# Per-tile edge counting in the neighbour aggregation: vector-engine one-hot tree sum replaced by per-slot matmuls on the tensor engine

A Trainium2 kernel in raw Bass, reviewed for correctness before it was run.

## The reference

~~~python
import numpy as np
import jax
import jax.numpy as jnp
def _softmax(x, axis=-1):
    return jax.nn.softmax(x, axis=axis)
def _gelu(x):
    return jax.nn.gelu(x, approximate=True)
def _silu(x):
    return jax.nn.silu(x)
def _sigmoid(x):
    return jax.nn.sigmoid(x)
def _layernorm(x, axis=-1, eps=1e-05):
    m = jnp.mean(x, axis=axis, keepdims=True)
    v = jnp.var(x, axis=axis, keepdims=True)
    return (x - m) / jnp.sqrt(v + eps)
def _scatter_add(tgt, idx, src, axis=0):
    return tgt.at[idx].add(src)
def _segment_sum(src, seg, n):
    return jax.ops.segment_sum(src, seg, n)
kernel_name = 'mk_gps_d1_gnn_r8_8b9cd9'
def setup_inputs(seed: int=0):
    np.random.seed(seed)
    _w = jnp.asarray
    def _rec_inputs():
        import jax
        import jax.numpy as jnp
        _gk = jax.random.key(seed)
        x = -8.776e-05 + 1 * jax.random.normal(jax.random.fold_in(_gk, 1), (6250, 512), jnp.float32)
        src = jax.random.randint(jax.random.fold_in(_gk, 2), (100000,), 0, 6250, jnp.int32)
        dst = jax.random.randint(jax.random.fold_in(_gk, 3), (100000,), 0, 6250, jnp.int32)
        _o = jnp.argsort(dst, stable=True)
        src = src[_o]
        dst = dst[_o]
        return (x, src, dst)
    x, src, dst = _rec_inputs()
    def _L0_gnn_setup():
        import jax, jax.numpy as jnp
        import numpy as np
        N_NODES = 1250
        N_EDGES = 20000
        IN_DIM = 512
        OUT_DIM = 512
        LN_EPS = 1e-05
        key = jax.random.key(seed)
        k_x, k_src, k_ws, k_wn = jax.random.split(key, 4)
        x = jax.random.normal(k_x, (N_NODES, IN_DIM), dtype=jnp.float32)
        edge_src = jax.random.randint(k_src, (N_EDGES,), 0, N_NODES, dtype=jnp.int32)
        edge_dst = jnp.repeat(jnp.arange(N_NODES, dtype=jnp.int32), N_EDGES // N_NODES)
        deg = jnp.full((N_NODES,), float(N_EDGES // N_NODES), dtype=jnp.float32)
        scale = 1.0 / np.sqrt(IN_DIM)
        W_self = jax.random.normal(k_ws, (OUT_DIM, IN_DIM), dtype=jnp.float32) * scale
        W_neigh = jax.random.normal(k_wn, (OUT_DIM, IN_DIM), dtype=jnp.float32) * scale
        bias = jnp.zeros((OUT_DIM,), dtype=jnp.float32)
        gamma = jnp.ones((OUT_DIM,), dtype=jnp.float32)
        beta = jnp.zeros((OUT_DIM,), dtype=jnp.float32)
        return {'x': x, 'edge_src': edge_src, 'edge_dst': edge_dst, 'deg': deg, 'W_self': W_self, 'W_neigh': W_neigh, 'bias': bias, 'gamma': gamma, 'beta': beta}
    _L0_gnn_all = _L0_gnn_setup()
    _L0_gnn_in = {k: v for k, v in _L0_gnn_all.items() if k in ('W_self', 'W_neigh', 'bias', 'gamma', 'beta')}
    del _L0_gnn_all
    def _L0_mix_setup():
        import jax, jax.numpy as jnp
        import numpy as np
        HEADS = 8
        DIM_HEAD = 64
        DIM = 512
        INNER = HEADS * DIM_HEAD
        SCALE = DIM_HEAD ** (-0.5)
        def _feature_map(t):
            return jax.nn.elu(t) + 1.0
        key = jax.random.key(seed)
        k1, k2, k3, k4 = jax.random.split(key, 4)
        b, n = (8, 512)
        x = jax.random.normal(k1, (b, n, DIM), dtype=jnp.float32)
        w_qkv = jax.random.normal(k2, (INNER * 3, DIM), dtype=jnp.float32) * DIM ** (-0.5)
        w_out = jax.random.normal(k3, (DIM, INNER), dtype=jnp.float32) * INNER ** (-0.5)
        b_out = jax.random.normal(k4, (DIM,), dtype=jnp.float32) * 0.01
        return {'x': x, 'w_qkv': w_qkv, 'w_out': w_out, 'b_out': b_out}
    _L0_mix_all = _L0_mix_setup()
    _L0_mix_in = {k: v for k, v in _L0_mix_all.items() if k in ('w_qkv', 'w_out', 'b_out')}
    del _L0_mix_all
    def _L0_ffn_setup():
        import jax, jax.numpy as jnp
        import numpy as np
        B, S, D, F, E, NS, K = (2, 256, 512, 256, 8, 2, 2)
        key = jax.random.key(seed)
        ks = jax.random.split(key, 6)
        scale = 0.02
        def p(k, shape):
            return jax.random.normal(k, shape, jnp.float32) * scale
        return {'x': jax.random.normal(ks[0], (B, S, D), jnp.float32), 'gate_w': p(ks[1], (E, D)), 'gate_b': jnp.zeros((E,), jnp.float32), 'sw1': p(ks[2], (NS, F, D)), 'sb1': jnp.zeros((NS, F), jnp.float32), 'sw2': p(ks[3], (NS, D, F)), 'sb2': jnp.zeros((NS, D), jnp.float32), 'rw1': p(ks[4], (E, F, D)), 'rb1': jnp.zeros((E, F), jnp.float32), 'rw2': p(ks[5], (E, D, F)), 'rb2': jnp.zeros((E, D), jnp.float32)}
    _L0_ffn_all = _L0_ffn_setup()
    _L0_ffn_in = {k: v for k, v in _L0_ffn_all.items() if k in ('gate_w', 'gate_b', 'sw1', 'sb1', 'sw2', 'sb2', 'rw1', 'rb1', 'rw2', 'rb2')}
    del _L0_ffn_all
    return {'x': x, 'src': src, 'dst': dst, 'L0_gnn_W_self': _L0_gnn_in['W_self'], 'L0_gnn_W_neigh': _L0_gnn_in['W_neigh'], 'L0_gnn_bias': _L0_gnn_in['bias'], 'L0_gnn_gamma': _L0_gnn_in['gamma'], 'L0_gnn_beta': _L0_gnn_in['beta'], 'L0_mix_w_qkv': _L0_mix_in['w_qkv'], 'L0_mix_w_out': _L0_mix_in['w_out'], 'L0_mix_b_out': _L0_mix_in['b_out'], 'L0_ffn_gate_w': _L0_ffn_in['gate_w'], 'L0_ffn_gate_b': _L0_ffn_in['gate_b'], 'L0_ffn_sw1': _L0_ffn_in['sw1'], 'L0_ffn_sb1': _L0_ffn_in['sb1'], 'L0_ffn_sw2': _L0_ffn_in['sw2'], 'L0_ffn_sb2': _L0_ffn_in['sb2'], 'L0_ffn_rw1': _L0_ffn_in['rw1'], 'L0_ffn_rb1': _L0_ffn_in['rb1'], 'L0_ffn_rw2': _L0_ffn_in['rw2'], 'L0_ffn_rb2': _L0_ffn_in['rb2']}
def reference(x, src, dst, L0_gnn_W_self, L0_gnn_W_neigh, L0_gnn_bias, L0_gnn_gamma, L0_gnn_beta, L0_mix_w_qkv, L0_mix_w_out, L0_mix_b_out, L0_ffn_gate_w, L0_ffn_gate_b, L0_ffn_sw1, L0_ffn_sb1, L0_ffn_sw2, L0_ffn_sb2, L0_ffn_rw1, L0_ffn_rb1, L0_ffn_rw2, L0_ffn_rb2):
    import jax
    import jax.numpy as jnp
    def _L0_gnn_ref(x, edge_src, edge_dst, deg, W_self, W_neigh, bias, gamma, beta):
        import jax, jax.numpy as jnp
        import numpy as np
        N_NODES = 1250
        N_EDGES = 20000
        IN_DIM = 512
        OUT_DIM = 512
        LN_EPS = 1e-05
        n = x.shape[0]
        h_self = jnp.einsum('nd,od->no', x, W_self)
        neigh_sum = jax.ops.segment_sum(x[edge_src], edge_dst, num_segments=n)
        neigh_mean = neigh_sum / jnp.maximum(deg, 1.0)[:, None]
        h_neigh = jnp.einsum('nd,od->no', neigh_mean, W_neigh)
        h = h_self + h_neigh + bias
        mu = jnp.mean(h, axis=-1, keepdims=True)
        var = jnp.mean(jnp.square(h - mu), axis=-1, keepdims=True)
        h = (h - mu) * jax.lax.rsqrt(var + LN_EPS)
        return h * gamma + beta
    def _L0_mix_ref(x, w_qkv, w_out, b_out):
        import jax, jax.numpy as jnp
        import numpy as np
        HEADS = 8
        DIM_HEAD = 64
        DIM = 512
        INNER = HEADS * DIM_HEAD
        SCALE = DIM_HEAD ** (-0.5)
        def _feature_map(t):
            return jax.nn.elu(t) + 1.0
        b, n, _ = x.shape
        h, d = (HEADS, DIM_HEAD)
        qkv = x @ w_qkv.T
        q, k, v = jnp.split(qkv, 3, axis=-1)
        reshape = lambda t: t.reshape(b, n, h, d).transpose(0, 2, 1, 3)
        q, k, v = (reshape(q), reshape(k), reshape(v))
        q = _feature_map(q * SCALE)
        k = _feature_map(k)
        k_cumsum = k.sum(axis=2)
        context = jnp.einsum('bhnd,bhne->bhde', k, v)
        out = jnp.einsum('bhnd,bhde->bhne', q, context)
        denom = jnp.einsum('bhnd,bhd->bhn', q, k_cumsum)[..., None] + 1e-08
        out = out / denom
        out = out.transpose(0, 2, 1, 3).reshape(b, n, h * d)
        return out @ w_out.T + b_out
    def _L0_ffn_ref(x, gate_w, gate_b, sw1, sb1, sw2, sb2, rw1, rb1, rw2, rb2):
        import jax, jax.numpy as jnp
        import numpy as np
        B, S, D, F, E, NS, K = (2, 256, 512, 256, 8, 2, 2)
        b, s, d = x.shape
        t = x.reshape(-1, d)
        T = t.shape[0]
        hs = jax.nn.gelu(jnp.einsum('td,nfd->ntf', t, sw1) + sb1[:, None, :], approximate=False)
        shared = jnp.einsum('ntf,ndf->td', hs, sw2) + sb2.sum(axis=0)
        logits = t @ gate_w.T + gate_b
        probs = jax.nn.softmax(logits, axis=-1)
        top_v, top_i = jax.lax.top_k(probs, K)
        cw = jnp.zeros_like(probs).at[jnp.arange(T)[:, None], top_i].add(top_v)
        hr = jax.nn.gelu(jnp.einsum('td,efd->etf', t, rw1) + rb1[:, None, :], approximate=False)
        oe = jnp.einsum('etf,edf->etd', hr, rw2) + rb2[:, None, :]
        routed = jnp.einsum('etd,te->td', oe, cw)
        return (shared + routed).reshape(b, s, d)
    deg = jnp.maximum(jax.ops.segment_sum(jnp.ones(dst.shape, jnp.float32), dst, num_segments=6250), 1.0)
    xn = _layernorm(x, axis=-1)
    x = x + _L0_gnn_ref(xn, src, dst, deg, L0_gnn_W_self, L0_gnn_W_neigh, L0_gnn_bias, L0_gnn_gamma, L0_gnn_beta) + _L0_mix_ref(xn[None], L0_mix_w_qkv, L0_mix_w_out, L0_mix_b_out)[0]
    x = x + _L0_ffn_ref(_layernorm(x, axis=-1)[None], L0_ffn_gate_w, L0_ffn_gate_b, L0_ffn_sw1, L0_ffn_sb1, L0_ffn_sw2, L0_ffn_sb2, L0_ffn_rw1, L0_ffn_rb1, L0_ffn_rw2, L0_ffn_rb2)[0]
    return x
_drawn_inputs = setup_inputs
def setup_inputs(seed=0):
    import zlib
    import numpy as np
    out = dict(_drawn_inputs(seed))
    spreads = {'L0_gnn_bias': (0.0, 0.1),
     'L0_gnn_gamma': (1.0, 0.2),
     'L0_gnn_beta': (0.0, 0.1),
     'L0_ffn_gate_b': (0.0, 0.69),
     'L0_ffn_sb1': (0.0, 0.421),
     'L0_ffn_sb2': (0.0, 0.1),
     'L0_ffn_rb1': (0.0, 0.8),
     'L0_ffn_rb2': (0.0, 0.406)}
    factors = {'L0_mix_w_qkv': 5.307,
     'L0_mix_w_out': 5.085,
     'L0_mix_b_out': 8.0,
     'L0_ffn_rw1': 3.57,
     'L0_ffn_rw2': 3.342}
    for name, (base, spread) in spreads.items():
        noise = np.random.default_rng([zlib.crc32(name.encode()), seed]).standard_normal(out[name].shape)
        drawn = base * np.exp(spread * noise) if base else spread * noise
        out[name] = jnp.asarray(drawn.astype(out[name].dtype))
    for name, factor in factors.items():
        out[name] = (out[name] * factor).astype(out[name].dtype)
    return out
~~~

## The kernel before

This version passed the check below.

Parts that the change does not touch are left out, as marked.

~~~python
from contextlib import ExitStack
import concourse.bass as bass
from concourse import mybir
ALU = mybir.AluOpType
ACT = mybir.ActivationFunctionType
AX_X = mybir.AxisListType.X
F32 = mybir.dt.float32
F16 = mybir.dt.float16
I32 = mybir.dt.int32
U32 = mybir.dt.uint32
RMAX = bass.bass_isa.ReduceOp.max
N, D = 6250, 512
E_EDGES = 100000
T = 125
NT = N // T
G = 2
NG = NT // G
GT = G * T
KC = D // 128
SLOTS = 17
SPAN = SLOTS * 128
EPAD = E_EDGES + SPAN
EP, EC = 125, E_EDGES // 125
NE, FE = 8, 256
NS = 2
FC = (NS + NE) * FE // 128
CH = 256
CAP = -(-N // CH) * CH
MINS = -(-2 * N // CH)
MAXS = 2 * N // CH + 2 * NE
T16 = T // 16 * 16
SPLIT = 9
NEWTON = 3
HID = (NS + NE) * FE
EPS = 1e-5
XS = 2048.0
QS = 16384.0
KVQ, SN, W1, W2, GW, HB, MH = range(7)
FFB = 4 * KC * FE
HELD = 4
OVER = NS + NE - HELD
PIECE = OVER * FFB // (NG - 1)
def gps_layer_kernel(nc, x, edges, dst_flat, w_kv, w_q, w_sn, w_out, w_gate, w_1, w_2, b_1, b_2, rows, gate_b, out):
    table = nc.dram_tensor("table", [N, 2 * D], F16).ap()
    xnt = nc.dram_tensor("xnt", [NG, 128, 2 * KC * GT], F16).ap()
    x2d = nc.dram_tensor("x2d", [NG, 128, G * D], F32).ap()
    table2 = nc.dram_tensor("table2", [N, 2 * D], F16).ap()
    x2t = nc.dram_tensor("x2t", [NG, 128, 2 * KC * GT], F16).ap()
    ffd = nc.dram_tensor("ffd", [128, OVER * FFB], F16).ap()
    slots = nc.dram_tensor("slots", [NE * CAP, 1], I32).ap()
    yd = nc.dram_tensor("yd", [MAXS * CH, D], F32).ap()
    with ExitStack() as ctx:
        def sb(name, shape, dt):
            return ctx.enter_context(nc.sbuf_tensor(name, shape, dt))
        names = """
            dst_in kvq_in sn_in ff_in0 ff_in1 small_in wout_in
            consts iota_set ident_set
            mx_done mx_all mx_scale w_conv_hi w_conv_lo ff_out ff_back
            edge_viol edge_cnt edge_sum edge_step sched_set
# ... lines 60 to 69 left out
            b2_in ix_in g_in ix_taken rows_landed ct_ps ct_act ct_dve ch_ps c_gelu c_hi c_lo cp_ps y_sb y_st
            sb2_sum dt_in0 dt_in1 dx_in0 dx_in1 yi_set yg_in0 yg_in1 d_f1 d_gelu d_hi d_lo d_f2 d_y d_res d_out0 d_out1
        """.split()
        sem = {n: ctx.enter_context(nc.semaphore(n)) for n in names}
        def pair(name):
            return [sem[name + "0"], sem[name + "1"]]
        Wsn = sb("Wsn", [128, 2, 8, D], F16)
        Wq = sb("Wq", [128, 2, KC, D], F16)
        Mh = sb("Mh", [128, 2, KC, D], F16)
        Wff = sb("Wff", [128, NS + NE, FFB], F16)
        over = Wff[:, HELD:].rearrange("p b n -> p (b n)")
        Wg = sb("Wg", [128, 2, KC, NE], F16)
        wgf = sb("wgf", [128, KC * NE], F32)
        b1 = sb("b1", [128, FC], F32)
        bias_bc = sb("bias_bc", [128, D], F32)
        gamma_bc = sb("gamma_bc", [128, D], F32)
        beta_bc = sb("beta_bc", [128, D], F32)
        gateb_bc = sb("gateb_bc", [128, NE], F32)
        ident = sb("ident", [128, 128], F32)
        blk = sb("blk", [128, 128], F32)
        ones = sb("ones", [128, 1], F32)
        ones16 = sb("ones16", [128, 1], F16)
        half = sb("half", [128, 1], F32)
        tiny = sb("tiny", [128, 1], F32)
        zeros16 = sb("zeros16", [1, D], F16)
        iota_i = sb("iota_i", [128, T], I32)
        iota_f = sb("iota_f", [128, T], F32)
        iota_e = sb("iota_e", [128, NE], F32)
        ebuf = [sb(f"ebuf{j}", [128, 2 * SLOTS], I32) for j in range(G)]
        ohs = sb("ohs", [128, SLOTS * T + SLOTS * T % 2], F16)
        ohc = [sb(f"ohc{j}", [128, T], F16) for j in range(G)]
        no_nodes = ohs[:, 0:2 * NE * CAP // 128].bitcast(I32)
        after = ohs[0:T, 0:2 * 3 * 2 * NT].bitcast(F32).rearrange("p (r n) -> p r n", r=3)
        row2 = ohs[0:T, 2 * 6 * NT:2 * 6 * NT + 2 * 64].bitcast(F32).rearrange("p (r n) -> p r n", r=4)
        mx = sb("mx", [128, 24], F32)
        mg = sb("mg", [128, 8], F32)
        ma = sb("ma", [128, 8], F32)
        mp = sb("mp", [128, 8], F32)
        sg = sb("sg", [128, 8], F32)
        si = sb("si", [128, 8], F32)
        sv = sb("sv", [128, 8], F32)
        S_KV, S_Q, S_H, S_W1, S_W2, S_G, S_ATT = range(7)
        ksum = sb("ksum", [128, KC], F32)
        kinv = sb("kinv", [128, KC], F32)
        sched = sb("sched", [1, NT + 2], I32)
        rounds = sb("rounds", [1, G, NG + 1], I32)
        st = sb("st", [T, 2, 6], F32)
        mv = sb("mv", [T, 2, 2], F32)
        vs = sb("vs", [T, 2, 1], F32)
        rs = sb("rs", [T, 2, 1], F32)
        dg = sb("dg", [T, 2, 2], F32)
        y0 = sb("y0", [T, 2], F32)
        gl = sb("gl", [T, 2, NE], F32)
        g8 = sb("g8", [T, 2, 8], F32)
        gi = sb("gi", [T, 2, 8], U32)
        gif = sb("gif", [T, 2, 2], F32)
        gs = sb("gs", [T, 2, 4], F32)
        ge = sb("ge", [T, 2, NE], F32)
        ew = sb("ew", [T, 2, 2], F32)
        choice = sb("choice", [T, 2, 2, NE], F32)
        chosen = sb("chosen", [T, 2, NE], F16)
        before = sb("before", [T, NE], F16)
        place = sb("place", [T, 2, NE], F32)
        placed = sb("placed", [T, 2, 2, NE], F32)
        posf = sb("posf", [T, 2, 2], F32)
        posi = sb("posi", [T, 2, 2], I32)
        tok = sb("tok", [T, 2], I32)
        eoff = sb("eoff", [128, NE], F32)
        wk = sb("wk", [T, NT, 2], F32)
        pos_all = sb("pos_all", [128, NT, 2], I32)
        pos = pos_all[0:T]
        yi = [sb(f"yi{b}", [128, 4], I32) for b in range(2)]
        wcur = [sb(f"wcur{b}", [T, 4], F32) for b in range(2)]
        tri16 = sb("tri16", [128, 128], F16)
        ident16 = sb("ident16", [128, 128], F16)
        ones16w = sb("ones16w", [128, 128], F16)
        idx = sb("idx", [128, 4], I32)
        sched2 = sb("sched2", [T, 16], I32)
        RING = SLOTS * 2 * D // 2
        region1 = sb("region1", [128, RING], F32)
        ring = [region1[:, :].bitcast(F16).rearrange("p (s n) -> p s n", s=SLOTS),
                over[:, 0:2 * RING].rearrange("p (s n) -> p s n", s=SLOTS)]
        oh = [held[:, 0:SLOTS * T].rearrange("p (s n) -> p s n", s=SLOTS)
              for held in (ohs, over[:, 2 * RING:2 * RING + SLOTS * T + SLOTS * T % 2])]
        halves = over[:, 2 * RING + SLOTS * T + SLOTS * T % 2 + 2:][:, 0:SLOTS // 2 * T].rearrange("p (s n) -> p s n", s=SLOTS // 2)
        at = [0]
        def carve(region, n, dt=F32, parts=128):
            words = n if dt == F32 else n // 2
            v = region[0:parts, at[0]:at[0] + words]
            at[0] += words
            assert at[0] <= region.shape[1]
            return v if dt == F32 else v.bitcast(dt)
        xa = [carve(region1, D, parts=T) for _ in range(2)]
        xn = [carve(region1, D, parts=T) for _ in range(2)]
        tab = [carve(region1, 2 * D, F16, T) for _ in range(2)]
        xT = carve(region1, 2 * KC * GT, F16).rearrange("p (s k n) -> p s k n", s=2, k=KC)
        ke = [carve(region1, D, parts=T) for _ in range(2)]
        kr = [carve(region1, D, parts=T) for _ in range(2)]
        kf = [carve(region1, D, parts=T) for _ in range(2)]
        vf = [carve(region1, D, parts=T) for _ in range(2)]
        kacc = carve(region1, D, parts=T)
        at[0] = 0
        tg = carve(region1, 2 * 2 * D, F16).rearrange("p (c n) -> p c n", c=2)
        tTc = carve(region1, 2 * KC * CH, F16).rearrange("p (s k n) -> p s k n", s=2, k=KC)
        gelc = carve(region1, 2 * CH).rearrange("p (c n) -> p c n", c=2)
        hTc = carve(region1, 2 * 2 * CH, F16).rearrange("p (s c n) -> p s c n", s=2, c=2)
        ysb = carve(region1, 2 * D).rearrange("p (c n) -> p c n", c=2)
        b2bc = carve(region1, NE * D).rearrange("p (e n) -> p e n", e=NE)
        at[0] = 0
        yr = [carve(region1, G * 2 * D).rearrange("p (j k n) -> p j k n", j=G, k=2) for _ in range(2)]
        res = [carve(region1, G * D).rearrange("p (j n) -> p j n", j=G) for _ in range(2)]
        region2 = sb("region2", [128, 11168], F32)
        at[0] = 0
        Wkv = carve(region2, 2 * KC * 2 * D, F16).rearrange("p (s k n) -> p s k n", s=2, k=KC)
        WoutT = carve(region2, KC * D).rearrange("p (k n) -> p k n", k=KC)
# ... lines 185 to 191 left out
        junk = carve(region2, EC)
        at[0] = 0
        d_i = carve(region2, EC).bitcast(I32)
        n_i = carve(region2, EC).bitcast(I32)
        at[0] = 0
        xg = carve(region2, G * D, parts=T).rearrange("p (j n) -> p j n", j=G)
        xTg = carve(region2, 2 * KC * GT, F16).rearrange("p (s k n) -> p s k n", s=2, k=KC)
# ... lines 199 to 209 left out
        mT = carve(region2, 2 * KC * GT, F16).rearrange("p (s k n) -> p s k n", s=2, k=KC)
        at[0] = 0
        tTd = [carve(region2, 2 * KC * GT, F16).rearrange("p (s k n) -> p s k n", s=2, k=KC) for _ in range(2)]
        geld = [carve(region2, 2 * GT).rearrange("p (c n) -> p c n", c=2) for _ in range(NS)]
# ... lines 214 to 216 left out
        bank = [ctx.enter_context(nc.psum_tensor(f"bank{b}", [128, 512], F32)) for b in range(8)]
# ... lines 218 to 239 left out
        FF = len(wlist)
# ... lines 241 to 245 left out
        NW = len(wlist)
        order = [FF, FF + 1, 0, FF + 2, FF + 3, 1, FF + 4, FF + 5, 2] + list(range(FF + 6, NW))
        wmm = nc.tensor.matmul
        def three(ps, xh, xl, wh, wl, first, last):
            wmm(ps, xh, wh, start=first, stop=False)
            wmm(ps, xh, wl, start=False, stop=False)
            return wmm(ps, xl, wh, start=False, stop=last)
        def past(i):
            return not isinstance(i, int) or i > 0
        def of(eng, value):
            return value if isinstance(value, int) else eng.to_reg(value)
        block = ctx.enter_context(nc.Block())
        @block.sync
        def _(sp):
# ... lines 260 to 263 left out
            sp.dma_start(gateb_bc[:], gate_b.partition_broadcast(128)).then_inc(sem["small_in"], 16)
            for r, t in enumerate((bias_bc, gamma_bc, beta_bc)):
                sp.dma_start(t[:], rows[r:r + 1, :].partition_broadcast(128)).then_inc(sem["small_in"], 16)
            for src, (held, _, _, loaded, _) in zip((w_kv, w_q, w_sn), wlist):
# ... lines 268 to 285 left out
            with sp.Fori(1, NG) as i:
                nodes(i)
                part = bass.ds((i - 1) * PIECE, PIECE)
                sp.dma_start(ffd[:, part], over[:, part]).then_inc(sem["ff_out"], 16)
            def edge_steps(g, j):
                t = 2 * g + j
# ... lines 292 to 347 left out
            for b in range(OVER):
                part = slice(b * FFB, (b + 1) * FFB)
                sp.dma_start(over[:, part], ffd[:, part]).then_inc(sem["ff_back"], 16)
            for e in range(NE):
                sp.dma_start(b2bc[:, e, :], b_2[e:e + 1, :].partition_broadcast(128)).then_inc(sem["b2_in"], 16)
# ... lines 353 to 378 left out
            for k in range(NS):
                sp.dma_start(sb2[:, k, :], b_2[NE + k:NE + k + 1, :].partition_broadcast(T)).then_inc(sem["b2_in"], 16)
            def load_turned(i, b, used=True):
                if used:
                    sp.wait_ge(sem["d_f1"], 2 * i - 2)
                sp.dma_start(tTd[b].rearrange("p s k n -> p (s k n)"), x2t[bass.ds(i, 1), :, :].rearrange("a p n -> (a p) n")).then_inc(pair("dt_in")[b], 16)
            def load_x2(i, b, used=True):
                if used:
                    sp.wait_ge(sem["d_res"], 2 * i - 2)
# ... lines 388 to 400 left out
        def _(pool):
# ... lines 402 to 453 left out
            def gathers(g, j):
                lo = pool.value_load(rounds[0:1, j, bass.ds(g, 1)], min_val=0, max_val=4000)
                hi = pool.value_load(rounds[0:1, j, bass.ds(g + 1, 1)], min_val=1, max_val=4000)
                with pool.Fori(lo, hi) as r:
                    edges_in, rows_free = pool.to_reg((r + 1) * 16), pool.to_reg(r + 1)
                    pool.wait_ge(sem["consts"], 1)
                    pool.wait_ge(pair("e_in")[j], edges_in)
                    pool.wait_ge(pair("agg_half")[j], rows_free)
                    for s in range(SPLIT):
# ... lines 463 to 465 left out
                        ).then_inc(pair("gathered_a")[j], 16)
                    pool.wait_ge(sem["consts"], 1)
                    pool.wait_ge(pair("agg_ps")[j], rows_free)
                    for s in range(SPLIT, SLOTS):
# ... lines 470 to 473 left out
            def dispatch(i):
                placed_in = of(pool, GATE_STEPS * i + 17)
                pool.wait_ge(sem["consts"], 1)
                pool.wait_ge(sem["gate_dve"], placed_in)
                for j in range(G):
# ... lines 479 to 503 left out
            def rows_of(r, turn):
                for c in range(2):
                    rows_free = of(pool, 2 * r - 1 + c)
                    pool.wait_ge(sem["consts"], 1)
                    if past(r):
                        pool.wait_ge(sem["ct_ps"], rows_free)
# ... lines 510 to 518 left out
            with pool.Fori(1, (total + 1) // 2 + 1) as m:
                for turn in (1, 0):
                    r = 2 * m - turn
                    list_in = pool.to_reg((r + 1) * 16)
                    pool.wait_ge(sem["consts"], 1)
                    pool.wait_ge(sem["ix_in"], list_in)
                    pool.nop().then_inc(sem["ix_taken"], 1)
                    rows_of(r, turn)
            all_out = pool.to_reg(total * 16 + 16)
            pool.wait_ge(sem["consts"], 1)
            pool.wait_ge(sem["y_st"], all_out)
            last_in = pool.to_reg((total + 1) // 2 * 64 + 32)
            pool.wait_ge(sem["consts"], 1)
            pool.wait_ge(sem["g_in"], last_in)
            pool.wait_ge(sem["x2_out"], 16 * NG)
            pool.wait_ge(sem["x2t_out"], 16 * NG)
            def chosen_rows(i, b, used=True):
                if used:
                    pool.wait_ge(sem["d_y"], 4 * i - 4)
                pool.tensor_copy(yi[b][:], pos_all[:, bass.ds(2 * i, 2), :].rearrange("p j k -> p (j k)")).then_inc(sem["yi_set"], 1)
                pool.tensor_copy(wcur[b][:], wk[:, bass.ds(2 * i, 2), :].rearrange("p j k -> p (j k)")).then_inc(sem["yi_set"], 1)
                slots_in = of(pool, 2 * i + 2)
                pool.wait_ge(sem["consts"], 1)
                pool.wait_ge(sem["yi_set"], slots_in)
                for j in range(G):
# ... lines 544 to 556 left out
        def _(act):
# ... lines 558 to 683 left out
            def store_rows(n):
                act.wait_ge(sem["y_sb"], 2 * n + 3)
                off = nc.s_assert_within((n - 1) * CH, 0, (MAXS - 1) * CH,
                                          skip_runtime_bounds_check_because="there are no more than MAXS steps")
                act.dma_start(yd[bass.ds(off, CH), :].rearrange("(p c) n -> p c n", p=128), ysb).then_inc(sem["y_st"], 16)
            turned_rows(0)
            for e in range(NE):
# ... lines 691 to 693 left out
                if e:
                    store_rows(lo)
                with act.Fori(lo + 1, hi) as r:
                    step(e, r)
                    store_rows(r)
# ... lines 699 to 723 left out
            shared(1, 1)
            with act.Fori(1, NG // 2) as m:
                for b in range(2):
                    shared(2 * m + b, b)
# ... lines 728 to 730 left out
        def _(pe):
            pe.wait_ge(sem["consts"], 8)
            pe.wait_ge(sem["ident_set"], 6)
            wmm(bank[6][:, :], zeros16[0:1, 0:128], zeros16[0:1, :], start=True, stop=False, skip_group_check=True).then_inc(sem["ctx_ps"], 1)
            pe.wait_ge(sem["w_conv_hi"], NW + 1)
            pe.wait_ge(sem["w_conv_lo"], NW + 1)
# ... lines 737 to 760 left out
            def context(i):
                for j in range(G):
                    pe.wait_ge(sem["kf"], 2 * i + j + 1)
                    pe.wait_ge(sem["v_sb"], 2 * i + j + 1)
                    for p in range(KC):
                        c = slice(128 * p, 128 * p + 128)
                        last = wmm(bank[6][:, c], vf[j][:, c], kf[j][:, c], start=False, stop=False, skip_group_check=True)
                    last.then_inc(sem["ctx_ps"], 1)
            turn(0)
            keys_values(0)
            turn(1)
            context(0)
            with pe.Fori(1, NG - 1) as i:
                keys_values(i)
                turn(i + 1)
                context(i)
            keys_values(NG - 1)
            context(NG - 1)
            pe.wait_ge(sem["edge_cnt"], NT)
            pe.wait_ge(sem["v_sb"], 2 * NG)
            wmm(bank[5][0:1, 0:52], ones[0:EP, :], cnt[0:EP, 0:52], start=True, stop=True).then_inc(sem["edge_sum"], 1)
            pe.wait_ge(sem["ksum_add"], 2 * NG + 1)
            for p in range(KC):
                last = wmm(bank[7][:, p:p + 1], kacc[:, 128 * p:128 * p + 128], ones[0:T, :], start=(p == 0), stop=True, skip_group_check=True)
            last.then_inc(sem["ksum_ps"], 1)
            pe.wait_ge(sem["ctx_sb"], 1)
            pe.wait_ge(sem["wout_in"], 32)
            for p in range(KC):
                wmm(bank[p][:, :], ctxT[:, p, :], WoutT[:, p, :], start=True, stop=True).then_inc(sem["m_ps"], 1)
            def aggregate(g, j):
                t = 2 * g + j
                lo = pe.value_load(rounds[0:1, j, bass.ds(g, 1)], min_val=0, max_val=4000)
                hi = pe.value_load(rounds[0:1, j, bass.ds(g + 1, 1)], min_val=1, max_val=4000)
                if past(t):
                    pe.wait_ge(sem["mean_sb"], t)
                wmm(bank[6][0:T, :], zeros16[0:1, 0:T], zeros16[0:1, :], start=True, stop=False, skip_group_check=True)
                wmm(bank[7][0:T, 0:1], zeros16[0:1, 0:T], zeros16[0:1, 0:1], start=True, stop=False, skip_group_check=True)
                with pe.Fori(lo, hi) as r:
                    pe.wait_ge(pair("onehot")[j], 6 * r + 6)
                    wmm(bank[7][0:T, 0:1], ohc[j][:], ones16[:], start=False, stop=False, skip_group_check=True)
                    pe.wait_ge(pair("gathered_a")[j], (r + 1) * (16 * SPLIT))
                    for s in range(SLOTS):
                        if s == SPLIT:
                            pe.wait_ge(pair("gathered_b")[j], (r + 1) * (16 * (SLOTS - SPLIT)))
                        for part in range(2):
                            last = wmm(bank[6][0:T, :], oh[j][:, s, :], ring[j][:, s, part * D:(part + 1) * D],
                                       start=False, stop=False, skip_group_check=True)
                            if s == SPLIT and part == 0:
                                last.then_inc(pair("ring_in")[j], 1)
                        if s == SPLIT - 1:
                            last.then_inc(pair("agg_half")[j], 1)
                    last.then_inc(pair("agg_ps")[j], 1)
                wmm(bank[6][0:T, 0:1], zeros16[0:1, 0:T], zeros16[0:1, 0:1], start=False, stop=True, skip_group_check=True).then_inc(sem["agg_end"], 1)
            def turn_normalised(i):
                for j in range(G):
                    pe.wait_ge(sem["tn_hi"], 2 * i + j + 1)
                    pe.wait_ge(sem["tn_lo"], 2 * i + j + 1)
                    pe.wait_ge(sem["x2_sb"], 2 * i + j + 1)
                    for part in range(2):
                        for k in range(KC):
                            c = part * D + k * 128
                            last = pe.transpose(parts16(j, T)[:, part, k, :], tab2[:, j, c:c + 128], ident16[0:T, 0:T])
                    last.then_inc(sem["tt_ps"], 1)
            def gate(i):
                pe.wait_ge(sem["tt_sb"], 2 * i + 2)
                for j in range(G):
                    for k in range(KC):
                        last = three(bank[2][0:T, 8 * j:8 + 8 * j], tT[:, 0, k, both(j)], tT[:, 1, k, both(j)],
                                     Wg[:, 0, k, :], Wg[:, 1, k, :], k == 0, k == KC - 1)
                    last.then_inc(sem["gate_ps"], 1)
            def places(i):
                pe.wait_ge(sem["gate_dve"], GATE_STEPS * i + 9)
                for j in range(G):
                    ps = bank[3][0:T, 8 * j:8 + 8 * j]
                    wmm(ps, tri16[0:T, 0:T], chosen[:, j, :], start=True, stop=False)
                    if j:
                        wmm(ps, ones16w[0:T, 0:T], chosen[:, 0, :], start=False, stop=False)
                    last = wmm(ps, ones16w[0:T, 0:T], before[:], start=False, stop=True)
                last.then_inc(sem["pos_ps"], 1)
            def group(i, prev, nxt):
# ... lines 841 to 843 left out
                for c in range(KC):
                    for k in range(KC):
                        f = slice(128 * c, 128 * c + 128)
                        ps = two(4 + c // 2)[:, c % 2, :]
                        wmm(ps, Wq[:, 0, k, f], xTg[:, 0, k, :], start=(k == 0), stop=False)
                        wmm(ps, Wq[:, 0, k, f], xTg[:, 1, k, :], start=False, stop=False)
                        last = wmm(ps, Wq[:, 1, k, f], xTg[:, 0, k, :], start=False, stop=(k == KC - 1))
                    if c % 2:
                        last.then_inc(sem["q_ps"], 1)
# ... lines 853 to 859 left out
                for j in range(G):
                    pe.wait_ge(sem["q_relu"], 2 * i + j + 1)
                    pe.wait_ge(sem["q_neg"], 2 * i + j + 1)
                    for k in range(KC):
                        three(bank[4 + j][0:T, :], xTg[:, 0, k, both(j)], xTg[:, 1, k, both(j)],
                              Wsn[:, 0, k, :], Wsn[:, 1, k, :], k == 0, False)
                    pe.wait_ge(sem["mt_hi"], 2 * i + j + 1)
                    pe.wait_ge(sem["mt_lo"], 2 * i + j + 1)
                    for k in range(KC):
                        last = three(bank[4 + j][0:T, :], mT[:, 0, k, both(j)], mT[:, 1, k, both(j)],
                                     Wsn[:, 0, KC + k, :], Wsn[:, 1, KC + k, :], False, k == KC - 1)
                    last.then_inc(sem["h_ps"], 1)
                    if j == 0:
# ... lines 873 to 875 left out
                        for c in range(2):
                            pe.wait_ge(sem["q_u"], 4 * i + 2 * c + 2)
                            for k in range(2):
                                last = wmm(two(c)[:, k, :], blk[:], qe[:, 2 * c + k, :], start=True, stop=True)
                            last.then_inc(sem["den_ps"], 1)
                        if nxt is not None:
# ... lines 882 to 903 left out
            group(1, 0, 2)
            with pe.Fori(2, NG - 1) as i:
                group(i, i - 1, i + 1)
            group(NG - 1, NG - 2, None)
# ... lines 908 to 911 left out
            pe.wait_ge(sem["gate_dve"], GATE_STEPS * NG)
            wmm(bank[2][0:T, 0:NE], ones16w[0:T, 0:T], before[:], start=True, stop=True).then_inc(sem["cnt_ps"], 1)
            pe.wait_ge(sem["sched2_set"], 1)
            def turn_rows(r):
# ... lines 916 to 926 left out
            def hidden(e, r):
# ... lines 928 to 931 left out
                for c in range(2):
                    ps = bank[0][:, c * CH:(c + 1) * CH]
                    for k in range(KC):
                        wmm(ps, w1(e, 0, k, c), tTc[:, 0, k, :], start=(k == 0), stop=False)
                        wmm(ps, w1(e, 0, k, c), tTc[:, 1, k, :], start=False, stop=False)
                        last = wmm(ps, w1(e, 1, k, c), tTc[:, 0, k, :], start=False, stop=(k == KC - 1))
# ... lines 938 to 1011 left out
        def _(dve):
            tt, ts, stt = dve.tensor_tensor, dve.tensor_scalar, dve.scalar_tensor_tensor
            for t, v in ((ones, 1.0), (ones16, 1.0), (half, -0.5), (tiny, 1e-8), (zeros16, 0.0), (ones16w, 1.0), (mx, 0.0), (before, 0.0)):
                dve.memset(t[:], v).then_inc(sem["consts"], 1)
            dve.memset(no_nodes, 0).then_inc(sem["disp_set"], 1)
            dve.memset(pos_all[:], 0).then_inc(sem["pos_set"], 1)
# ... lines 1018 to 1038 left out
            for n, (held, _, _, loaded, total_in) in enumerate(wlist):
                dve.wait_ge(sem[loaded], total_in)
                dve.tensor_reduce(mx[:, column[n]:column[n] + 1], held, AX_X, ALU.max, apply_absolute_value=True).then_inc(sem["mx_done"], 1)
            dve.wait_ge(sem["small_in"], 96)
            dve.tensor_reduce(mg[:, GW:GW + 1], wgf[:], AX_X, ALU.max, apply_absolute_value=True).then_inc(sem["mx_done"], 1)
            dve.tensor_reduce(mg[:, HB:HB + 1], b1[:], AX_X, ALU.max, apply_absolute_value=True).then_inc(sem["mx_done"], 1)
            dve.wait_ge(sem["mx_done"], NW + 2)
            n0 = 0
# ... lines 1047 to 1068 left out
            tt(sv[:, S_W2:S_W2 + 1], si[:, W2:W2 + 1], si[:, HB:HB + 1], ALU.mult).then_inc(sem["mx_scale"], 1)
            for step, n in enumerate(order):
                held, dst, grp, _, _ = wlist[n]
                dve.wait_ge(sem["w_conv_hi"], step + 1)
# ... lines 1073 to 1076 left out
            def statistics(i, src):
# ... lines 1078 to 1080 left out
                for j in range(G):
                    stats_in = of(dve, 4 * i + j + 1)
                    dve.wait_ge(sem["consts"], 1)
                    dve.wait_ge(sem["ln_step"], stats_in)
                    dve.bn_aggr(mv[:, j, :], st[:, j, :]).then_inc(sem["ln_step"], 1)
# ... lines 1086 to 1088 left out
            def normal(i, src, ready, done, f):
# ... lines 1090 to 1093 left out
                for j in range(G):
                    stats_in = of(dve, base + j + 1)
                    dve.wait_ge(sem["consts"], 1)
                    dve.wait_ge(done, stats_in)
                    dve.bn_aggr(mv[:, j, :], st[:, j, :]).then_inc(done, 1)
# ... lines 1099 to 1121 left out
            def keys(i):
# ... lines 1123 to 1125 left out
                for j in range(G):
# ... lines 1127 to 1130 left out
                    tt(kf[j], ke[j], kr[j], ALU.add).then_inc(sem["kf"], 1)
            def counts(i):
                for j in range(G):
                    if past(2 * i + j):
# ... lines 1135 to 1142 left out
            lo_t(0)
            counts(0)
            with dve.Fori(0, NG - 1) as i:
                rows_a(i + 1)
                keys(i)
                lo_t(i + 1)
                counts(i + 1)
            keys(NG - 1)
            dve.wait_ge(sem["edge_sum"], 1)
            CS, ST, EN, KA, KB, U = (row[:, r, :] for r in range(6))
# ... lines 1153 to 1167 left out
            ts(EN[:, 0:NT], EN[:, 0:NT], SPAN - 1.0, 1.0 / SPAN, ALU.add, ALU.mult).then_inc(sem["edge_step"], 1)
            dve.wait_ge(sem["edge_step"], 11)
            each = [row[:, r, 0:2 * (NG + 1)].rearrange("p (j n) -> p j n", j=G) for r in (3, 4)]
            of_tile = row[:, 6, 0:NT].bitcast(I32)
            ts(of_tile, EN[:, 0:NT], -0.5 + 1.0 / 8192, 1.0, ALU.add, ALU.max).then_inc(sem["edge_step"], 1)
            dve.wait_ge(sem["edge_step"], 12)
            dve.tensor_copy(each[0][:, :, 1:NG + 1], of_tile.rearrange("p (g j) -> p j g", j=G)).then_inc(sem["edge_step"], 1)
            a, b, d, n = each[0], each[1], 1, 13
            while d < NG + 1:
                dve.wait_ge(sem["edge_step"], n)
                dve.tensor_copy(b[:, :, 0:d], a[:, :, 0:d]).then_inc(sem["edge_step"], 1)
                tt(b[:, :, d:NG + 1], a[:, :, d:NG + 1], a[:, :, 0:NG + 1 - d], ALU.add).then_inc(sem["edge_step"], 1)
                a, b, d, n = b, a, 2 * d, n + 2
            dve.wait_ge(sem["edge_step"], n)
            dve.tensor_copy(rounds[:], a).then_inc(sem["edge_step"], 1)
            dve.wait_ge(sem["edge_step"], n + 1)
            dve.tensor_copy(sched[:, 0:NT], ST[:, 0:NT]).then_inc(sem["sched_set"], 1)
            def onehots(g, j):
                t = 2 * g + j
                made_in = pair("onehot")[j]
                lo = dve.value_load(rounds[0:1, j, bass.ds(g, 1)], min_val=0, max_val=4000)
                hi = dve.value_load(rounds[0:1, j, bass.ds(g + 1, 1)], min_val=1, max_val=4000)
                value = of(dve, 3 + t)
                dve.wait_ge(sem["consts"], 1)
                dve.wait_ge(sem["iota_set"], value)
                with dve.Fori(lo, hi) as r:
                    dve.wait_ge(pair("e_in")[j], (r + 1) * 16)
                    dve.wait_ge(pair("agg_ps")[j], r + 1)
                    tt(oh[j], iota_f[:, None, :].broadcast_to([128, SLOTS, T]),
                       ebuf[j][:, 1:2 * SLOTS:2][:, :, None].broadcast_to([128, SLOTS, T]), ALU.is_equal).then_inc(made_in, 1)
                    dve.wait_ge(made_in, 6 * r + 1)
                    with nc.allow_low_precision("counts of at most 17 are whole numbers in float16"):
                        tt(halves, oh[j][:, 0:8, :], oh[j][:, 8:16, :], ALU.add).then_inc(made_in, 1)
                        for n, left in enumerate((4, 2, 1)):
                            made = of(dve, 6 * r + 2 + n)
                            dve.wait_ge(sem["consts"], 1)
                            dve.wait_ge(made_in, made)
                            tt(halves[:, 0:left, :], halves[:, 0:left, :], halves[:, left:2 * left, :], ALU.add).then_inc(made_in, 1)
                        made = of(dve, 6 * r + 5)
                        dve.wait_ge(sem["consts"], 1)
                        dve.wait_ge(made_in, made)
                        tt(ohc[j][:], halves[:, 0, :], oh[j][:, SLOTS - 1, :], ALU.add).then_inc(made_in, 1)
                ts(iota_f[:], iota_f[:], float(T), None, ALU.add).then_inc(sem["iota_set"], 1)
            dve.wait_ge(sem["ctx_ps"], 2 * NG + 1)
            tt(ctxT, bank[6][:, :].rearrange("p (k n) -> p k n", k=KC), blk[:, None, :].broadcast_to([128, KC, 128]),
               ALU.mult).then_inc(sem["ctx_sb"], 1)
            dve.wait_ge(sem["wout_in"], 32)
            dve.wait_ge(sem["small_in"], 96)
            tt(beta_bc[0:T, :], beta_bc[0:T, :], Mf[0:T, 0, :], ALU.add).then_inc(sem["beta_set"], 1)
            dve.wait_ge(sem["ksum_ps"], 1)
            ts(ksum[:], bank[7][:, 0:KC], 1e-30, None, ALU.max).then_inc(sem["ksum_sb"], 1)
            dve.wait_ge(sem["ksum_sb"], 1)
            dve.reciprocal(kinv[:], ksum[:]).then_inc(sem["ksum_sb"], 1)
            dve.wait_ge(sem["ksum_sb"], 2)
            dve.wait_ge(sem["beta_set"], 1)
            for p in range(KC):
                dve.wait_ge(sem["m_ps"], p + 1)
                ts(Mf[:, p, :], bank[p][:, :], kinv[:, p:p + 1], None, ALU.mult).then_inc(sem["mf_set"], 1)
            dve.wait_ge(sem["mf_set"], KC)
            dve.tensor_reduce(mg[:, MH:MH + 1], Mf.rearrange("p k n -> p (k n)"), AX_X, ALU.max,
                              apply_absolute_value=True).then_inc(sem["mf_max"], 1)
            dve.wait_ge(sem["disp_set"], 4)
            dve.wait_ge(sem["slots_out"], 32)
            dve.wait_ge(sem["sched_set"], 1)
            onehots(0, 0)
            dve.wait_ge(sem["mh_all"], 1)
            scales(MH, MH + 1, sem["mh_scale"], 0)
            ts(sv[:, S_ATT:S_ATT + 1], si[:, MH:MH + 1], 1 / QS, None, ALU.mult).then_inc(sem["mh_scale"], 1)
            dve.wait_ge(sem["mh_hi"], 1)
            stt(Mh[:, 1].rearrange("p k n -> p (k n)"), Mf.rearrange("p k n -> p (k n)"), sg[:, MH:MH + 1],
                Mh[:, 0].rearrange("p k n -> p (k n)"), ALU.mult, ALU.subtract).then_inc(sem["mh_done"], 1)
            dve.wait_ge(sem["mh_done"], 1)
# ... lines 1240 to 1254 left out
            def gate(i):
                done, base = sem["gate_dve"], GATE_STEPS * i
                dve.wait_ge(sem["gate_ps"], 2 * i + 2)
                stt(gl[:], bank[2][0:T, 0:16].rearrange("p (j e) -> p j e", j=G), sv[0:T, S_G:S_G + 1],
                    gateb_bc[0:T, None, :].broadcast_to([T, G, NE]), ALU.mult, ALU.add).then_inc(done, 1)
                logits_in = of(dve, base + 1)
                dve.wait_ge(sem["consts"], 1)
                dve.wait_ge(done, logits_in)
                for j in range(G):
                    dve.max(g8[:, j, :], gl[:, j, :]).then_inc(done, 1)
                largest_in = of(dve, base + 3)
                dve.wait_ge(sem["consts"], 1)
                dve.wait_ge(done, largest_in)
                for j in range(G):
# ... lines 1269 to 1375 left out
            CN, KA, KB, SH = (row2[:, r, :] for r in range(4))
# ... lines 1377 to 1410 left out
            def turned_rows(r):
# ... lines 1412 to 1414 left out
                dve.tensor_copy(tTc[:, :, :, 128:256], parts16(3, 128)).then_inc(sem["ct_dve"], 1)
            def made(e, n):
                for j in range(2):
                    dve.wait_ge(sem["cp_ps"], 2 * n + j)
# ... lines 1419 to 1465 left out
GATE_STEPS = 19
NORM_STEPS = 6 + 3 * NEWTON
def kernel(**inputs):
# ... lines 1469 to 1499 left out
    args = [nc.dram_tensor(k, v.shape, mybir.dt.from_np(v.dtype), kind="ExternalInput").ap() for k, v in arrays.items()]
    args.append(nc.dram_tensor("out", [N, D], F32, kind="ExternalOutput").ap())
# ... lines 1502 to 1505 left out
~~~

## The change

The neighbour mean needs the number of edges that land on each node of a tile. The earlier version summed the 17 one-hot slots on the vector engine in a tree and gave the tensor engine one column matmul per round. This version drops the tree and its two buffers: the tensor engine multiplies each slot's one-hot by a column of ones, accumulating in the same PSUM column. The vector engine then does one instruction per round, and the one-hot semaphore counts one per round.

~~~diff
--- before.py
+++ after.py
@@ -96,9 +96,8 @@
         iota_f = sb("iota_f", [128, T], F32)
         iota_e = sb("iota_e", [128, NE], F32)
         ebuf = [sb(f"ebuf{j}", [128, 2 * SLOTS], I32) for j in range(G)]
         ohs = sb("ohs", [128, SLOTS * T + SLOTS * T % 2], F16)
-        ohc = [sb(f"ohc{j}", [128, T], F16) for j in range(G)]
         no_nodes = ohs[:, 0:2 * NE * CAP // 128].bitcast(I32)
         after = ohs[0:T, 0:2 * 3 * 2 * NT].bitcast(F32).rearrange("p (r n) -> p r n", r=3)
         row2 = ohs[0:T, 2 * 6 * NT:2 * 6 * NT + 2 * 64].bitcast(F32).rearrange("p (r n) -> p r n", r=4)
         mx = sb("mx", [128, 24], F32)
@@ -150,9 +149,8 @@
         ring = [region1[:, :].bitcast(F16).rearrange("p (s n) -> p s n", s=SLOTS),
                 over[:, 0:2 * RING].rearrange("p (s n) -> p s n", s=SLOTS)]
         oh = [held[:, 0:SLOTS * T].rearrange("p (s n) -> p s n", s=SLOTS)
               for held in (ohs, over[:, 2 * RING:2 * RING + SLOTS * T + SLOTS * T % 2])]
-        halves = over[:, 2 * RING + SLOTS * T + SLOTS * T % 2 + 2:][:, 0:SLOTS // 2 * T].rearrange("p (s n) -> p s n", s=SLOTS // 2)
         at = [0]
         def carve(region, n, dt=F32, parts=128):
             words = n if dt == F32 else n // 2
             v = region[0:parts, at[0]:at[0] + words]
@@ -795,14 +793,14 @@
                     pe.wait_ge(sem["mean_sb"], t)
                 wmm(bank[6][0:T, :], zeros16[0:1, 0:T], zeros16[0:1, :], start=True, stop=False, skip_group_check=True)
                 wmm(bank[7][0:T, 0:1], zeros16[0:1, 0:T], zeros16[0:1, 0:1], start=True, stop=False, skip_group_check=True)
                 with pe.Fori(lo, hi) as r:
-                    pe.wait_ge(pair("onehot")[j], 6 * r + 6)
-                    wmm(bank[7][0:T, 0:1], ohc[j][:], ones16[:], start=False, stop=False, skip_group_check=True)
+                    pe.wait_ge(pair("onehot")[j], r + 1)
                     pe.wait_ge(pair("gathered_a")[j], (r + 1) * (16 * SPLIT))
                     for s in range(SLOTS):
                         if s == SPLIT:
                             pe.wait_ge(pair("gathered_b")[j], (r + 1) * (16 * (SLOTS - SPLIT)))
+                        wmm(bank[7][0:T, 0:1], oh[j][:, s, :], ones16[:], start=False, stop=False, skip_group_check=True)
                         for part in range(2):
                             last = wmm(bank[6][0:T, :], oh[j][:, s, :], ring[j][:, s, part * D:(part + 1) * D],
                                        start=False, stop=False, skip_group_check=True)
                             if s == SPLIT and part == 0:
@@ -1194,20 +1192,8 @@
                     dve.wait_ge(pair("e_in")[j], (r + 1) * 16)
                     dve.wait_ge(pair("agg_ps")[j], r + 1)
                     tt(oh[j], iota_f[:, None, :].broadcast_to([128, SLOTS, T]),
                        ebuf[j][:, 1:2 * SLOTS:2][:, :, None].broadcast_to([128, SLOTS, T]), ALU.is_equal).then_inc(made_in, 1)
-                    dve.wait_ge(made_in, 6 * r + 1)
-                    with nc.allow_low_precision("counts of at most 17 are whole numbers in float16"):
-                        tt(halves, oh[j][:, 0:8, :], oh[j][:, 8:16, :], ALU.add).then_inc(made_in, 1)
-                        for n, left in enumerate((4, 2, 1)):
-                            made = of(dve, 6 * r + 2 + n)
-                            dve.wait_ge(sem["consts"], 1)
-                            dve.wait_ge(made_in, made)
-                            tt(halves[:, 0:left, :], halves[:, 0:left, :], halves[:, left:2 * left, :], ALU.add).then_inc(made_in, 1)
-                        made = of(dve, 6 * r + 5)
-                        dve.wait_ge(sem["consts"], 1)
-                        dve.wait_ge(made_in, made)
-                        tt(ohc[j][:], halves[:, 0, :], oh[j][:, SLOTS - 1, :], ALU.add).then_inc(made_in, 1)
                 ts(iota_f[:], iota_f[:], float(T), None, ALU.add).then_inc(sem["iota_set"], 1)
             dve.wait_ge(sem["ctx_ps"], 2 * NG + 1)
             tt(ctxT, bank[6][:, :].rearrange("p (k n) -> p k n", k=KC), blk[:, None, :].broadcast_to([128, KC, 128]),
                ALU.mult).then_inc(sem["ctx_sb"], 1)
~~~

## The check

The check is the build for the chip, then a run in the instruction-level simulator with its race detector on. The run must end, and the outputs must be finite and agree with the reference within bounds. The ways it can end:

A. it passes
B. a data race: two accesses to the same memory (SBUF, PSUM or DRAM) that nothing orders, a PSUM bank conflict among them
C. a semaphore race: a wait that different increments can meet, or an increment or clear that is not ordered with a wait and can change what the wait sees
D. deadlock or hang: instructions wait on each other for ever, whether the build finds the cycle, the simulator stops, or the run times out
E. NaN or inf turns up in an output or on the way
F. wrong values: finite, but they differ from the reference by more than the check allows
G. a read of memory that was never written or still holds another tile's data, or an access out of bounds
H. the build refuses the kernel: no space, an operand or instruction that the hardware rules do not allow, or a check of the builder such as low-precision accumulation
I. the chip stops the program with an error

## The review, before the run

**`onehot` counts.** Before, one round raised `made_in` by 1 + 1 + 3 + 1 = 6 and PE waited for `6 * r + 6`. Now `tt(oh[j], ...)` raises it once and PE waits for `r + 1`. `r` runs on from `lo` to `hi` out of `rounds`, so the total stays in step across tiles of one `j`. Pool's visible waits do not use this semaphore. SP's `edge_steps` is not shown. If it held a `6 * r` wait on `onehot`, it would hang. `ring_in`, however, is raised after PE has waited for `onehot`, `gathered_a` and `gathered_b`, which is all that reloading `ebuf[j]` needs.

**`oh[j]`: DVE writes, PE reads.** The next write waits for `agg_ps[j] >= r + 1`. That increment sits on the last bank 6 matmul of slot 16, issued after slot 16's new count matmul. The Trainium skill's TensorE page says matmuls start and end in program order, so the new readers are covered. The new matmul does not assign `last`, so `ring_in`, `agg_half` and `agg_ps` stay on the same bank 6 matmuls.

**PSUM bank 7.** The zero matmul with `start=True` opens `bank[7][0:T, 0:1]`, and seventeen matmuls per round add to it with `start=False`. `mean_sb` guards reuse, and `agg_end` comes from a later PE matmul. No new reader appears. The shapes are lhsT [128, 125] and rhs [128, 1], giving [125, 1]. Bank 6 already used the same one-hot slices as stationary operands. `ones16` is set before PE passes `consts >= 8`.

**Numerics.** The one-hots are 0 or 1 and the sum is fp32, so the counts are exact and equal to the old ones.

**Removed buffers.** `halves` and `ohc` have no visible use left. Removing them frees space and drops the low-precision adds.

**`iota_f`: the doubtful place.** `tt(oh[j], iota_f[:, None, :].broadcast_to(...), ...)` reads `iota_f`. After the loop, `ts(iota_f[:], iota_f[:], float(T), None, ALU.add)` rewrites it on the same engine.

In the old body, `dve.wait_ge(made_in, 6 * r + 1)` followed the one-hot, with further waits up to `6 * r + 5`. The compare had therefore completed before DVE reached the `ts`. The only instruction possibly in flight was the `ohc` add, which does not touch `iota_f`.

In the new body nothing stands between them:
- In a tile with one round, DVE waits for `e_in` and `agg_ps`, issues the compare over 17 × 125 elements, leaves the loop and issues the `ts`.
- With several rounds, the next round's `agg_ps` wait covers the earlier compares, but never the last one.
- The wait on `iota_set >= 3 + t` comes only at the next `onehots` call. It orders the next read after the write, not this write after this read.

So each of the 50 tiles has an unordered read and write of `iota_f` on DVE. The datapath streams in order, so silicon would probably give right values. The race detector is the question.

The kernel appears to guard this kind of pair elsewhere. `dve.wait_ge(sem["beta_set"], 1)` stands before the writes to `Mf`, which the `beta_bc` add has read on the same engine. `dve.wait_ge(sem["mh_done"], 1)` directly follows DVE's own last visible read of `Mf`. Those waits suggest that program order on DVE is not accepted as ordering. If the detector does exempt a same-engine write after read, nothing else visible breaks.

**Least trust:** the `ts` on `iota_f` right after the loop. A wait for `made_in >= hi` before it would close the gap.

Chances: A 38%, B 50%, C 2%, D 5%, E 1%, F 1%, G 1%, H 1%, I 1%.

Forecast: B

## The result

The version failed with a data race.

~~~text
RaceCondition: Single-core race (core 0)
WRITE(iota_f) without proper synchronization with prior op READ(iota_f) which is DVE instruction #570, but this WRITE is only synchronized with DVE instructions through #568.
Prior Instruction I-7575 : DVE TensorTensor wait:S[agg_ps0]>=R[DVE_tmp_7569] out=[dt.float16@ohs_set:[[2126, 128], [1, 2125]]] in=[dt.float32@iota_f_set:[[125, 128], [0, 17], [1, 125]], dt.int32@ebuf0_set+1:[[34, 128], [2, 17], [0, 125]]] op=AluOpType.is_equal  update:S[onehot0]++1
Current Instruction I-7578 : DVE TensorScalarPtr out=[dt.float32@iota_f_set:[[125, 128], [1, 125]]] in=[dt.float32@iota_f_set:[[125, 128], [1, 125]], 125] op0=AluOpType.add reverse0=False op1=AluOpType.bypass reverse1=False apply_transpose=False is_tensor_scalar_addr=False is_scalar_tensor_tensor=False is_tensor_tensor_scan=False negate_second_output=False  update:S[iota_set]++1
~~~

## The repair

A later version passed the same check. Against the failing version:

~~~diff
--- before.py
+++ after.py
@@ -1187,18 +1187,21 @@
                 hi = dve.value_load(rounds[0:1, j, bass.ds(g + 1, 1)], min_val=1, max_val=4000)
                 value = of(dve, 3 + t)
                 dve.wait_ge(sem["consts"], 1)
                 dve.wait_ge(sem["iota_set"], value)
                 with dve.Fori(lo, hi) as r:
                     dve.wait_ge(pair("e_in")[j], (r + 1) * 16)
                     dve.wait_ge(pair("agg_ps")[j], r + 1)
                     tt(oh[j], iota_f[:, None, :].broadcast_to([128, SLOTS, T]),
                        ebuf[j][:, 1:2 * SLOTS:2][:, :, None].broadcast_to([128, SLOTS, T]), ALU.is_equal).then_inc(made_in, 1)
+                made = of(dve, hi)
+                dve.wait_ge(sem["consts"], 1)
+                dve.wait_ge(made_in, made)
                 ts(iota_f[:], iota_f[:], float(T), None, ALU.add).then_inc(sem["iota_set"], 1)
             dve.wait_ge(sem["ctx_ps"], 2 * NG + 1)
             tt(ctxT, bank[6][:, :].rearrange("p (k n) -> p k n", k=KC), blk[:, None, :].broadcast_to([128, KC, 128]),
                ALU.mult).then_inc(sem["ctx_sb"], 1)
             dve.wait_ge(sem["wout_in"], 32)
             dve.wait_ge(sem["small_in"], 96)
             tt(beta_bc[0:T, :], beta_bc[0:T, :], Mf[0:T, 0, :], ALU.add).then_inc(sem["beta_set"], 1)
             dve.wait_ge(sem["ksum_ps"], 1)
             ts(ksum[:], bank[7][:, 0:KC], 1e-30, None, ALU.max).then_inc(sem["ksum_sb"], 1)
~~~

## Why

**The fault.** After the change, one round on DVE is two waits and one instruction:

`tt(oh[j], iota_f[:, None, :].broadcast_to([128, SLOTS, T]), ...)`

It reads `iota_f` and raises `made_in`, which is `onehot0` or `onehot1`. When the `Fori` ends, the next instruction on the same engine that touches `iota_f` is

`ts(iota_f[:], iota_f[:], float(T), None, ALU.add).then_inc(sem["iota_set"], 1)`

It rewrites all 125 columns in place. Between the last compare and this write, DVE waits for nothing that shows the compare has finished.

**How the message comes about.** I-7575 is the compare: it reads `iota_f` and `ebuf0`, writes `ohs` and raises `onehot0`, so `j` is 0. I-7578 is the `ts`; its printed line carries no wait. The compare is DVE instruction #570, and the write is ordered only behind DVE instructions through #568, so the checker reports the pair.

The printed code shows two ways for DVE to learn, before it reaches the `ts`, that a compare has ended. One is to wait on `onehot[j]` itself. The other goes through PE: PE waits `onehot[j] >= r + 1` and later raises `agg_ps[j]`, and DVE's next-round wait for `agg_ps[j]` then covers this round's compare. For the last round of a tile there is no next round before the `ts`. The second way comes too late, and the change had removed the first.

`dve.wait_ge(sem["iota_set"], value)` at the head of `onehots` orders the next tile's read behind this write. It does nothing for this write behind the earlier read.

**Why the earlier version passed.** The tree sum began with `dve.wait_ge(made_in, 6 * r + 1)`. Its purpose was to let the first add read `oh[j]`, but it also proved the compare complete before DVE could reach the `ts`. The instruction that could still be running at loop exit was the `ohc` add, which does not touch `iota_f`. Removing the tree removed this second effect of its wait.

**The repair.** The working line is `dve.wait_ge(made_in, made)` with `made = of(dve, hi)`, placed after the loop. Each round raises `onehot[j]` once. Rounds of one `j` are numbered through from tile to tile, as `r + 1` in PE's wait also assumes. After round `hi - 1` the count is therefore `hi`, and only when that last compare has completed.

This is a cure. The `ts` is really held until the read is over; the checker is not merely told to look away. One wait per tile is enough, because only the last compare is left uncovered.

`dve.wait_ge(sem["consts"], 1)` in the repair orders nothing here. That count was met long before, and the same line precedes other register-valued waits in the file. Whether the repair would pass without it was not run.

**What has nothing to do with it.** The seventeen count matmuls into `bank[7][0:T, 0:1]`, PE's wait for `r + 1`, and the removal of `ohc` and `halves` all stay in the version that passed.

**Not settled.** The message does not say which tile or trip was caught, nor which instruction is #569. The failing run gives no output values.

## On a chip

Nothing shown settles whether a chip would give wrong one-hots here. The Trainium skill's VectorE page reports stale data, as measured on trn2, for a same-engine read after write with no semaphore, and says that the pipeline drain does not make that safe; it gives no measurement for a write after a read, which is the case here. That both instructions stream in order through one engine makes harm look unlikely, but that is an inference.

## The review in hindsight

The review was right in letter, buffer and line. The deciding step was to ask what else the deleted wait had done: "The compare had therefore completed before DVE reached the `ts`." It then walked the new body to the loop's exit and separated the rounds that `agg_ps` covers from the last one, "but never the last one". It also closed the false exit: the `iota_set` wait orders the next read after the write, "not this write after this read". The wait it proposed, `made_in >= hi`, is the one the repair adds.

Its open question was whether the checker exempts a same-engine write after a read. It looked for evidence in the code and found `dve.wait_ge(sem["beta_set"], 1)` before the writes to `Mf`, a wait whose visible use is exactly such a pair. That was good ground, and 38% on a pass was cautious beside it.

The conditional worry about SP's `edge_steps` is closed by the repaired version, which keeps one increment per round and passes. No real flaw in the reasoning was found.

## What to carry to other kernels

When a change deletes instructions, list every wait that goes with them and ask what each one proved besides feeding its own reader; here the waits inside the tree sum were also the only visible thing ordering a tile's last compare before the rewrite of `iota_f`. Check the exit of the loop separately from its body: a handshake that covers round r in round r + 1 leaves the last round uncovered for whatever follows without a wait of its own. This check did not take program order on DVE as ordering between this read and this write, so before an in-place update on DVE look for a wait that shows the earlier read of the same buffer has completed.
